# A change to a kernel

A Trainium2 kernel in raw Bass. Each change is traced through the code before it is run; then its result is given, and at the end why.

## The inputs

From the reference program:

~~~python
kernel_name = 'mk_flamingo_gated_d1_seqx_r4_d9e327'
~~~

The reference program's inputs, by name, type and shape:

~~~text
x: float32 [16, 512, 256]
ctx_512: float32 [16, 64, 128]
g_xattn: float32 [1]
g_ffn: float32 [1]
L0_xattn_Wk: float32 [256, 256]
L0_xattn_bk: float32 [256]
L0_xattn_Wq: float32 [256, 256]
L0_xattn_bq: float32 [256]
L0_xattn_Wv: float32 [256, 256]
L0_xattn_bv: float32 [256]
L0_xattn_Wck: float32 [128, 256]
L0_xattn_bck: float32 [256]
L0_xattn_Wcq: float32 [256, 256]
L0_xattn_bcq: float32 [256]
L0_xattn_Wcv: float32 [128, 256]
L0_xattn_bcv: float32 [256]
L0_xattn_Wp: float32 [256, 256]
L0_xattn_bp: float32 [256]
L0_ffn_router_w: float32 [256, 16]
L0_ffn_router_bias: float32 [16]
L0_ffn_expert_gate_w: float32 [15, 256, 128]
L0_ffn_expert_up_w: float32 [15, 256, 128]
L0_ffn_expert_down_w: float32 [15, 128, 256]
L0_ffn_conv_w: float32 [128, 256, 3]
L0_ffn_shared_up_w: float32 [256, 128]
L0_ffn_shared_down_w: float32 [128, 256]
~~~

## The kernel

This version passes the check below. Parts that the changes do not touch are left out, as marked.

~~~python
from contextlib import ExitStack
import concourse.bass as bass
from concourse import mybir
ALU = mybir.AluOpType
ACT = mybir.ActivationFunctionType
F32 = mybir.dt.float32
BF16 = mybir.dt.bfloat16
I32 = mybir.dt.int32
U32 = mybir.dt.uint32
AX = mybir.AxisListType.X
P = 128
HEAD_GROUP = 4
BIG = 1.0e30
EPS = 1e-5
PARTS = {
    "pro": (False, False, True), "first": (False, True, True), "mid": (True, True, True),
    "last": (True, True, False), "post": (True, False, False),
}
class Events:
# ... lines 20 to 23 left out
    def start(self, kind, b):
        n = {k: len(self.names(k)) for k in PARTS}
        if kind == "pro":
            return self.credit
        if kind == "first":
            return self.credit + n["pro"]
        if kind == "mid":
            return self.credit + n["pro"] + n["first"] + (b - 1) * n["mid"]
        end = self.credit + n["pro"] + n["first"] + (self.last_batch - 1) * n["mid"]
        return end if kind == "last" else end + n["last"]
    def upto(self, kind, b, name):
        return self.start(kind, b) + self.names(kind).index(name) + 1
    def slot(self, kind, name, ring):
        before = self.start(kind, 1) - self.credit
        return (before + self.names(kind).index(name)) % ring
ROUTE_UNITS = {(0, 12): ("rT", 0), (0, 13): ("rT", 1), (0, 14): ("rT", 2), (0, 15): ("rT", 3), (0, 17): ("rl",), (1, 9): ("rk",)}
ROUTE_STEPS = {(0, 0): "stats", (0, 2): "aggregate", (0, 10): "normalise", (0, 18): "max", (0, 19): "shift", (0, 22): "sum",
               (1, 0): "invert", (1, 1): "probs", (1, 2): "top", (1, 3): "index", (1, 4): "as float",
# ... lines 42 to 50 stand in the diff
    H, D = 16, C // 16
    E, N = router_w.shape[1], B * T
    KC, QT = C // P, T // P
    HU = H // KC
    ALLC = 3 * T + TC
    Q0, CQ0, K0, KC0 = 0, T, 2 * T, 3 * T
    STACK, MROWS = 6 * D, 3
    SCALE = 1.0 / D ** 0.5
    RING = 3
# ... lines 60 to 62 left out
    PT_SLOT = {n: i for i, n in enumerate(GROUP[2:])}
# ... lines 64 to 71 left out
    def scalar_units(kind):
        prev, cur, nxt = PARTS[kind]
        out = []
        for c in range(KC):
            if nxt and c == 0:
                out += [("xT", t) for t in range(QT)]
            if nxt:
# ... lines 79 to 90 left out
    def vector_units(kind):
        prev, cur, nxt = PARTS[kind]
# ... lines 93 to 105 left out
        if nxt:
# ... lines 107 to 109 left out
        out += slots(1, ("sm", 0), nxt, prev)
        if cur:
            out += [("tU", 1, 0, "x"), ("tU", 1, 0, "s")]
        if nxt:
            out += [("sm", 0, k) for k in range(SM_MID, NSM)]
        return out
    def of_current(names):
        return lambda kind: names if PARTS[kind][1] else []
    def of_next(names):
        return lambda kind: names if PARTS[kind][2] else []
    LB = B - 1
# ... lines 121 to 124 left out
    YADD = Events(lambda kind: ([(1, 1)] if PARTS[kind][0] else []) + ([(0, 0), (0, 1), (1, 0)] if PARTS[kind][1] else []),
                  LB, credit=4)
    SPLIT = Events(of_next([0, 1]), LB)
    MSPLIT = Events(of_current([0, 1]), LB)
    LN = Events(of_next([0]), LB)
    scr = nc.dram_tensor("qk_scratch", (KC, 3, P, ALLC), BF16, kind="Internal").ap()
    mscr = nc.dram_tensor("max_scratch", (KC, 3, HU * 2 * T), BF16, kind="Internal").ap()
    with ExitStack() as st:
        def sb(name, shape, dt=F32):
            return st.enter_context(nc.sbuf_tensor(name, shape, dt))
# ... lines 135 to 164 left out
        q32 = sb("q32", [P, ALLC])
        parts = sb("parts", [P, 3, ALLC], BF16)
# ... lines 167 to 185 left out
        before, ones = sb("before", [P, P], BF16), sb("ones", [P, P], BF16)
# ... lines 187 to 202 left out
        raw = {n: pt[0][:, i, :].rearrange("p (k c) -> p k c", k=KC) for i, n in enumerate(("q", "cq", "k"))}
        raw_ck = pt[0][:, 3, 0:C]
        passed = sem("passed")
        weights_in = sem("weights_in")
# ... lines 207 to 219 left out
        split_done = sem("split_done")
        h_ready = sem("h_ready")
        r_ready = sem("r_ready")
        m_ready = sem("m_ready")
# ... lines 224 to 248 left out
        def over_batches(eng, body):
            body("pro", 0)
            body("first", 0)
# ... lines 252 to 256 left out
        def _(sp):
# ... lines 258 to 264 left out
            def write_parts(kind, b, c):
                sp.wait_ge(split_done, SPLIT.upto(kind, b, c))
                if kind != "pro":
                    sp.wait_ge(stack_in[c], (b + 1) * 7 * 16)
                sp.dma_start(scr[c].rearrange("s p t -> p s t"), parts[:, :, :]).then_inc(scr_written, 16)
            def read_stack(kind, b, c):
                sp.wait_ge(scr_written, 16 * SPLIT.upto(kind, b, c))
# ... lines 272 to 275 left out
                at = 0
                for n in (3, 2, 1):
                    sp.dma_start(stack[c][at:at + n * D, :, 0:K0], rows[0:n * D, :, 0:K0]).then_inc(stack_in[c], 16)
                    at += n * D
                at = 0
                for first, n in ((0, 2), (0, 2), (0, 1), (2, 1)):
                    sp.dma_start(stack[c][at:at + n * D, :, K0:ALLC],
                                 rows[first * D:(first + n) * D, :, K0:ALLC]).then_inc(stack_in[c], 16)
                    at += n * D
# ... lines 285 to 292 left out
            wnat = {"q": W["Wq"], "cq": W["Wcq"], "k": W["Wk"]}
            for n, w in wnat.items():
                sp.dma_start(raw[n], w.rearrange("(k p) c -> p k c", p=P)).then_inc(weights_in, 16)
            sp.dma_start(raw_ck, W["Wck"]).then_inc(weights_in, 16)
            sp.dma_start(wv[:, :, :], W["Wv"].rearrange("(k p) c -> p k c", p=P)).then_inc(weights_in, 16)
            sp.dma_start(wcv[:, :], W["Wcv"]).then_inc(weights_in, 16)
            for i, n in enumerate(("bq", "bcq", "bk", "bck")):
                sp.dma_start(bias_rows[2 * i:2 * i + 2, :], W[n].rearrange("(c p) -> c p", p=P)).then_inc(weights_in, 16)
            for c in range(KC):
                for t in range(QT):
                    sp.dma_start(bv[:, c, t, :], W["bv"][c * P:(c + 1) * P].partition_broadcast(P)).then_inc(weights_in, 16)
            sp.dma_start(bcv[:, :], W["bcv"].partition_broadcast(P)).then_inc(weights_in, 16)
            sp.dma_start(bpg[:, :], W["bp"].partition_broadcast(P)).then_inc(weights_in, 16)
            sp.dma_start(gate[:, :], g_xattn.partition_broadcast(P)).then_inc(weights_in, 16)
            sp.dma_start(wp[:, :, :], W["Wp"].rearrange("(k p) c -> p k c", p=P)).then_inc(weights_in, 16)
# ... lines 308 to 314 left out
            def body(kind, b, two_ahead=True):
                prev, cur, nxt = PARTS[kind]
                if cur:
                    max_rows(kind, b, 0)
                if nxt and two_ahead:
                    sp.wait_ge(xn_ready, LN.upto(kind, b, 0))
                    load_x(1 if kind == "pro" else b + 2)
                elif nxt:
                    sp.wait_ge(xn_ready, LN.upto(kind, b, 0))
                    load_x(B - 1)
                if nxt and two_ahead:
                    sp.wait_ge(scalar_filled, SU.upto(kind, b, ("xT", QT - 1)))
# ... lines 327 to 330 left out
                if nxt:
# ... lines 332 to 344 left out
                if nxt:
# ... lines 346 to 348 left out
            body("first", 0)
            with sp.Fori(1, B - 2) as b:
                body("mid", b)
            body("mid", B - 2, two_ahead=False)
# ... lines 353 to 355 left out
        def _(pool):
# ... lines 357 to 394 left out
            def scatter(b, i):
# ... lines 396 to 398 left out
                pool.indirect_dma_start(
                    out=lists[:, :], out_offset=bass.IndirectOffsetOnAxis(ap=slot[:, i:i + 1], axis=0),
                    in_=tokens[:, i % QT:i % QT + 1], in_offset=None).then_inc(scattered, 16)
            def rstd_of(n):
                pool.wait_ge(mv_ready, n)
                pool.sem_inc(passed, 1)
                pool.tensor_scalar(rstd[:, :], mv[:, :, 1], EPS, None, ALU.add).then_inc(rstd_step, 1)
                pool.wait_ge(rstd_step, n)
                pool.tensor_tensor(rstd[:, :], rstd[:, :], half[:, :], ALU.pow).then_inc(rstd_ready, 1)
            def split_max(kind, b, c):
# ... lines 409 to 414 left out
                h, m, l = (mparts[:, :, i, :] for i in range(3))
                pool.tensor_copy(h, src).then_inc(msplit_step, 1)
                pool.wait_ge(msplit_step, 3 * n - 2)
                pool.tensor_tensor(mres[:, :, :], src, h, ALU.subtract).then_inc(msplit_step, 1)
                pool.wait_ge(msplit_step, 3 * n - 1)
                pool.sem_inc(passed, 1)
                pool.tensor_copy(m, mres[:, :, :]).then_inc(msplit_step, 1)
                pool.wait_ge(msplit_step, 3 * n)
# ... lines 423 to 428 stand in the diff
                    if name[0] == "X":
                        continue
                    s = PT_SLOT[name]
                    pool.wait_ge(scalar_drained, SU.upto(kind, b, ("st", c, len(GROUP) * g + k)))
                    pool.sem_inc(passed, 1)
                    if name[0] == "A":
                        v, pat = pt[g][:, s, 0:P], [[1, P]]
                    else:
# ... lines 437 to 446 left out
            def body(kind, b):
                prev, cur, nxt = PARTS[kind]
                for c in range(KC):
                    if cur:
                        split_max(kind, b, c)
                    if kind == "pro" and c == 0:
                        rstd_of(1)
                    if prev and c == 0:
                        add_cross(kind, b, 1, 1)
                        pool.wait_ge(xr_in, b * 16)
                        for t in range(QT):
                            last = pool.tensor_tensor(xr[:, t, :], xr[:, t, :], bpg[:, :], ALU.add)
                        last.then_inc(xres_ready, 1)
                    if cur and c == 1:
                        add_cross(kind, b, 0, 1)
                    if prev and c == 0:
# ... lines 463 to 469 stand in the diff
                        add_cross(kind, b, c, 0)
                    elif prev:
                        for g in range(2):
                            for i in SCATTERS.get((c, g), ()):
                                scatter(b, i)
            pool.wait_ge(setup_vec, 7)
            pool.wait_ge(y_added, 4)
            pool.wait_ge(route_vec, 6)
# ... lines 478 to 483 left out
        def _(act):
            act.wait_ge(weights_in, 16 * NW)
# ... lines 486 to 491 left out
            def transposed(kind, b):
                for t in range(QT):
                    act.wait_ge(scalar_filled, SU.upto(kind, b, ("xT", t)))
                    ps = bank(kind, ("xT", t))
# ... lines 496 to 499 left out
            def projected(kind, b, c):
                n = SPLIT.upto(kind, b, c)
                if n > 1 if kind == "pro" else True:
                    act.wait_ge(split_done, n - 1)
                for i, (at, w) in enumerate(((Q0, T), (CQ0, T), (K0, T), (KC0, TC))):
                    act.wait_ge(scalar_filled, SU.upto(kind, b, ("proj", c, i)))
                    act.activation(q32[:, at:at + w], bank(kind, ("proj", c, i))[:, 0:w], ACT.Identity,
                                   bias=bias[:, 2 * i + c:2 * i + c + 1]).then_inc(scalar_drained, 1)
            def split_part(kind, b, c, part, quarter):
                n = SPLIT.upto(kind, b, c)
                if quarter == 0 and part == 0:
# ... lines 511 to 513 left out
                if part == 1:
                    act.wait_ge(r_ready, 4 * n - 3 + quarter)
                cols = slice(quarter * ALLC // 4, (quarter + 1) * ALLC // 4)
                act.activation(parts[:, part, cols], q32[:, cols], ACT.Copy).then_inc(m_ready if part else h_ready, 1)
            def unnormalised(kind, b, w, c, g):
# ... lines 519 to 522 left out
                elif PARTS[kind][0]:
# ... lines 524 to 536 left out
            def body(kind, b):
                prev, cur, nxt = PARTS[kind]
                for c in range(KC):
                    if nxt and c == 0:
                        transposed(kind, b)
                    if nxt:
                        projected(kind, b, c)
                    if cur:
                        for k in range(NST):
                            exponentials(kind, b, c, k)
                            for part, first in enumerate((SPLIT_H, SPLIT_M)):
                                if nxt and k in range(first, first + 8, 2):
                                    split_part(kind, b, c, part, (k - first) // 2)
# ... lines 550 to 556 left out
                    elif nxt:
                        for part in range(2):
                            for quarter in range(4):
                                split_part(kind, b, c, part, quarter)
# ... lines 561 to 564 left out
        def _(dve):
            dve.memset(zeros[:, :], 0).then_inc(route_vec, 1)
            dve.wait_ge(weights_in, 16 * NW)
            for i, n in enumerate(("q", "cq", "k")):
# ... lines 569 to 575 left out
            dve.tensor_scalar(wp[:, :, :], wp[:, :, :], gate[:, 0:1], None, ALU.mult).then_inc(setup_vec, 1)
            dve.tensor_scalar(bpg[:, :], bpg[:, :], gate[:, 0:1], None, ALU.mult).then_inc(y_added, 4)
# ... lines 578 to 609 left out
            def ln_apply(n):
                dve.wait_ge(rstd_ready, n)
                for t in range(QT):
                    last = dve.tensor_scalar(xn[:, t, :], xt[:, t, :], mv[:, t, 0:1], rstd[:, t:t + 1],
                                             ALU.subtract, ALU.mult)
# ... lines 615 to 631 left out
            def link(ins):
                chained[0] += 1
                ins.then_inc(route_step, 1)
            def linked(b):
                dve.wait_ge(route_step, (b - 1) * CHAIN + chained[0])
            def route_step_of(kind, b, what):
# ... lines 638 to 650 left out
                elif what == "normalise":
                    dve.wait_ge(rstd2_ready, b)
                    for t in range(QT):
                        last = dve.tensor_scalar(xn2[:, t, :], xr[:, t, :], mv2[:, t, 0:1], rstd2[:, t:t + 1],
                                                 ALU.subtract, ALU.mult)
# ... lines 656 to 668 left out
                elif what == "shift":
                    linked(b)
                    dve.tensor_tensor(logit[:, :, :], logit[:, :, :], m4[:, :].unsqueeze(2).to_broadcast(bc),
                                      ALU.subtract).then_inc(logits_shifted, 1)
# ... lines 673 to 678 left out
                elif what == "probs":
                    linked(b)
                    link(dve.tensor_tensor(prob[:, :, :], prob[:, :, :], z4[:, :].unsqueeze(2).to_broadcast(bc), ALU.mult))
# ... lines 682 to 693 left out
                elif what == "as float":
# ... lines 695 to 704 left out
                elif what == "both":
                    linked(b)
                    dve.tensor_tensor(both[:, :, :], hot[0][:, :, :], hot[1][:, :, :], ALU.add).then_inc(hot_ready, 1)
                    dve.tensor_scalar(wid2[:, :, :], topf[:, :, :], float(E - 1), gate2[:, 0:1], ALU.is_equal, ALU.mult)
                    link(dve.reciprocal(s4[:, :], s4[:, :]))
                elif what == "weigh":
                    linked(b)
                    link(dve.tensor_tensor(w2[:, :, :], top[:, :, 0:2], s4[:, :].unsqueeze(2).to_broadcast([P, QT, 2]),
                                           ALU.mult))
# ... lines 714 to 720 left out
                elif what == "identity":
                    linked(b)
                    link(dve.tensor_tensor(wid2[:, :, :], w2[:, :, :], wid2[:, :, :], ALU.mult))
                elif what == "weights":
                    linked(b)
                    link(dve.tensor_reduce(keep["identity"][:, bass.ds((b - 1) * QT, QT)], wid2[:, :, :], axis=AX,
                                           op=ALU.add))
                    link(dve.scalar_tensor_tensor(out=keep["weight"][:, bass.ds((b - 1) * QT, QT), :], in0=w2[:, :, :],
                                                  scalar=gate2[:, 0:1], in1=wid2[:, :, :], op0=ALU.mult,
                                                  op1=ALU.subtract))
                elif what == "at":
                    dve.wait_ge(vector_drained, VU.upto(kind, b, ("rk",)))
                    for k in range(2):
                        link(dve.tensor_tensor(hot[k][:, :, :], hot[k][:, :, :], place[:, :, :], ALU.mult))
                elif what == "slots":
                    linked(b)
                    for k in range(2):
                        last = dve.tensor_reduce(slotf[:, k, :], hot[k][:, :, :], axis=AX, op=ALU.add)
                    link(last)
                    dve.wait_ge(scattered, 16 * (2 * QT * b - 2))
                    link(dve.tensor_copy(tokens[:, :], tok[:, :]))
                    assert chained[0] == CHAIN, chained
                else:
                    linked(b)
# ... lines 745 to 761 stand in the diff
                        ln_stats(LN.upto(kind, b, 0) + 1)
                    if PARTS[kind][2] and (c, k) == LN_ROWS:
                        dve.wait_ge(scalar_filled, SU.upto(kind, b, ("xT", QT - 1)))
# ... lines 765 to 773 stand in the diff
                                route_step_of(kind, b, table[c, k])
            def maxima(kind, b, c, ks):
                for k in ks:
                    what, qt, h, n = MAXU[k]
                    ps = filled(kind, b, ("sm", c, k))
                    if what == "cross":
                        src, dst = ps[:, :].rearrange("p (h t) -> p h t", t=TC), nmax[c][:, qt, :, 1]
                    else:
# ... lines 782 to 788 left out
            def normalise(kind, b, c, g):
                n = 2 * YADD.upto(kind, b, (c, g)) - 2 * YADD.credit
                h = HU * c + HEAD_GROUP * g
                for w, dst in (("x", yc[g][:, :, :, :]), ("s", y[:, :, h:h + HEAD_GROUP, :])):
# ... lines 793 to 797 left out
                    dve.tensor_tensor(dst, ps[:, :, :, 0:D], recip[w][:, :, :].unsqueeze(3).to_broadcast([P, QT, HEAD_GROUP, D]),
                                      ALU.mult).then_inc(vector_drained, 1)
# ... lines 800 to 807 left out
            def body(kind, b):
                prev, cur, nxt = PARTS[kind]
# ... lines 810 to 821 left out
                for c in range(KC):
                    other = 1 - c
                    if c == 1:
                        if nxt:
# ... lines 826 to 829 left out
                    work = cur if c == 0 else nxt
# ... lines 831 to 840 left out
        def _(pe):
# ... lines 842 to 874 left out
            def transpose_inputs(kind, b):
                pe.wait_ge(xn_ready, LN.upto(kind, b, 0))
                pe.wait_ge(ctx_in, 32 * LN.upto(kind, b, 0))
                for t in range(QT):
                    ps = claim_s(kind, b, ("xT", t))
# ... lines 880 to 884 left out
            def transpose_sums(kind, b, c, g):
                for w in ("x", "s"):
                    ps = claim_v(kind, b, ("tU", c, g, w))
                    pe.wait_ge(pv_drained, PV.upto(kind, b, (w, c, g)) if PARTS[kind][1] and not (c, g) == (1, 1)
# ... lines 889 to 963 left out
            def route_unit(kind, b, name):
# ... lines 965 to 976 left out
                else:
                    pe.wait_ge(hot_ready, b)
                    for t in range(QT + 1):
                        srcs = [(before, t)] if t < QT else []
                        srcs += [(ones, u) for u in range(t)]
                        for i, (m, u) in enumerate(srcs):
# ... lines 983 to 985 left out
            def main(kind, b, c):
                prev, cur, nxt = PARTS[kind]
                work = cur if c == 0 else nxt
                other = 1 - c
                if work:
                    pe.wait_ge(stack_in[other], 16 * 7 * (b + 1 if c == 0 else LN.upto(kind, b, 0)))
# ... lines 992 to 1032 left out
            def body(kind, b):
                prev, cur, nxt = PARTS[kind]
                if cur:
                    value_products(kind, b, 1)
                if nxt:
# ... lines 1038 to 1042 left out
                if nxt:
                    pe.wait_ge(scalar_drained, SU.upto(kind, b, ("xT", QT - 1)))
# ... lines 1045 to 1047 left out
                if nxt:
                    projections(kind, b, 0, (1, 2, 3))
                if prev:
                    output_projection(kind, b)
                main(kind, b, 0)
                if nxt:
                    value_products(kind, b, 0)
                if cur:
                    transpose_sums(kind, b, 0, 1)
                    transpose_max(kind, b, 1)
                if nxt:
# ... lines 1059 to 1065 stand in the diff
    ER, C, I = W["expert_gate_w"].shape
    E = ER + 1
    KC = C // P
    NT = expert_tiles(N, ER)
    xn_rows, lists, results = sc["xn_rows"], sc["lists"], sc["results"]
    with ExitStack() as st:
        def sb(name, shape, dt=F32):
            return st.enter_context(nc.sbuf_tensor(name, shape, dt))
        def ps(name):
            return st.enter_context(nc.psum_tensor(name, [P, 512], F32))
# ... lines 1076 to 1083 stand in the diff
        ends = [sb(f"ends{i}", [P, E]) for i in range(2)]
        num_i, num = sb("num_i", [1, NT], I32), sb("num", [1, NT])
        ge = sb("ge", [1, NT, ER])
        jump = sb("jump", [P, E])
        spare_row = sb("spare_row", [P, 1])
        row = keep["row"][:, :, :].rearrange("p b t -> p (b t)")
        ROWS = row.shape[1]
        past = sb("past", [P, ROWS, ER])
        back = sb("back", [P, ROWS])
        jumps = sb("jumps", [1, NT, ER])
        expert, offset = sb("expert", [1, NT]), sb("offset", [1, NT])
        NSTEP = NT + 4
        table = sb("table", [1, NSTEP, 4], I32)
        rows_i = sb("rows_i", [1, NT], I32)
        idx = [sb(f"idx{r}", [P, 1], I32) for r in range(LANES)]
        xg = [sb(f"xg{r}", [P, C]) for r in range(LANES)]
        xT = [sb(f"xTe{r}", [P, KC, P]) for r in range(2)]
        sg = [sb(f"sg{r}", [P, I]) for r in range(2)]
        hh = [sb(f"hh{r}", [P, I]) for r in range(2)]
        hT = [sb(f"hT{r}", [P, P]) for r in range(2)]
        yo = [sb(f"yo{r}", [P, C]) for r in range(LANES)]
        psX = [ps(f"psX{r}") for r in range(2)]
        psGU = [ps(f"psGU{r}") for r in range(2)]
        psH = [ps(f"psH{r}") for r in range(2)]
        psY = [ps(f"psY{r}") for r in range(2)]
        weights_in, pool_setup, table_step, table_ready = sem("c_weights"), sem("c_pool"), sem("table_step"), sem("table_ready")
# ... lines 1110 to 1112 left out
        xT_filled, xT_drained = sem("cxT_filled"), sem("cxT_drained")
        gu_filled, silu_ready, h_ready = sem("cgu_filled"), sem("silu_ready"), sem("ch_ready")
        hT_filled, hT_drained = sem("hT_filled"), sem("hT_drained")
        y_filled, y_drained = sem("cy_filled"), sem("cy_drained")
        y_saved = [sem(f"cy_saved{r}") for r in range(LANES)]
        block = st.enter_context(nc.Block())
        @block.sync
        def _(sp):
# ... lines 1121 to 1127 stand in the diff
            def fetch(i, r, k):
                if not isinstance(k, int) or k > 0:
                    sp.wait_ge(x_in[r], 16 * k)
                row = sp.value_load(rows_i[0:1, bass.ds(i, 1)], min_val=0, max_val=ER * N)
                sp.dma_start(idx[r][:, :], lists[bass.ds(row, P), :]).then_inc(idx_in[r], 16)
            def save(i, r):
                sp.wait_ge(y_drained, i + 1)
                sp.dma_start(results.rearrange("(n p) c -> n p c", p=P)[i], yo[r][:, :]).then_inc(y_saved[r], 16)
# ... lines 1136 to 1138 left out
            with sp.Fori(2, NT // LANES) as k:
# ... lines 1140 to 1142 left out
            for i in range(NT - LAG, NT):
                save(i, i % LANES)
            for r in range(LANES):
                sp.wait_ge(y_saved[r], 16 * NT // LANES)
        @block.gpsimd
        def _(pool):
            pool.memset(ident[:, :], 0.0).then_inc(pool_setup, 1)
            pool.memset(table[:, :, :], 0).then_inc(pool_setup, 1)
            pool.iota(num_i[:, :], pattern=[[1, NT]], base=0, channel_multiplier=0).then_inc(pool_setup, 1)
# ... lines 1152 to 1156 left out
            def gather(r, k):
                if not isinstance(k, int) or k > 0:
                    pool.wait_ge(xT_filled, (k - 1) * LANES + r + 1)
                pool.wait_ge(idx_in[r], 16 * (k + 1))
                pool.sem_inc(passed, 1)
                pool.indirect_dma_start(out=xg[r][:, :], out_offset=None, in_=xn_rows[:, :],
                                        in_offset=bass.IndirectOffsetOnAxis(ap=idx[r][:, 0:1], axis=0)).then_inc(x_in[r], 16)
            for r in range(LANES):
                gather(r, 0)
            with pool.Fori(1, NT // LANES) as k:
                for r in range(LANES):
                    gather(r, k)
        def over_tiles(eng, step):
            for j in range(LANES):
                step(j, j, [j >= s for s in range(4)])
            with eng.Fori(1, NT // LANES) as k:
                for r in range(LANES):
                    step(k * LANES + r, r, [True] * 4)
            for j in range(NT, NT + 3):
                step(j, j % LANES, [j - s < NT for s in range(4)])
        @block.scalar
        def _(act):
            def step(j, r, on):
                if on[0]:
                    act.wait_ge(xT_filled, j + 1)
                    if not isinstance(j, int) or j >= 2:
                        act.wait_ge(gu_filled, j - 1)
                    act.activation(xT[r % 2][:, :, :].rearrange("p k t -> p (k t)"), psX[r % 2][:, 0:C],
                                   ACT.Copy).then_inc(xT_drained, 1)
                if on[1]:
                    q = (r - 1) % 2
                    act.wait_ge(gu_filled, j)
                    if not isinstance(j, int) or j >= 3:
                        act.wait_ge(h_ready, j - 2)
                    act.activation(sg[q][:, :], psGU[q][:, 0:I], ACT.Silu).then_inc(silu_ready, 1)
                if on[3]:
                    q = (r - 3) % 2
                    act.wait_ge(y_filled, j - 2)
                    lane = (r - 3) % LANES
                    if not isinstance(j, int) or j - 3 >= LANES:
                        act.wait_ge(y_saved[lane], rounds(j, r) * 16)
                    act.activation(yo[lane][:, :], psY[q][:, 0:C], ACT.Copy).then_inc(y_drained, 1)
# ... lines 1199 to 1205 stand in the diff
            for r in range(LANES):
                step(LANES + r, r, [True] * 4)
            with act.Fori(2, NT // LANES) as k:
                round_of[0] = k
                for r in range(LANES):
                    step(k * LANES + r, r, [True] * 4)
            for j in range(NT, NT + 3):
                step(j, j % LANES, [j - s < NT for s in range(4)])
        @block.vector
        def _(dve):
            n = [0]
            def link(ins):
                n[0] += 1
                ins.then_inc(table_step, 1)
                dve.wait_ge(table_step, n[0])
# ... lines 1221 to 1223 left out
            link(dve.tensor_tensor(tiles[:, :], counts, starts, ALU.subtract))
            link(dve.tensor_scalar(tiles[:, :], tiles[:, :], float(P - 1), None, ALU.add))
# ... lines 1226 to 1234 left out
            link(dve.scalar_tensor_tensor(out=jump[:, :], in0=tiles[:, :], scalar=-float(P), in1=jump[:, :],
                                          op0=ALU.mult, op1=ALU.add))
            bc = [1, NT, ER]
            link(dve.tensor_tensor(ge[:, :, :], num[:, :].unsqueeze(2).to_broadcast(bc),
                                   ends[src][0:1, 0:ER].unsqueeze(1).to_broadcast(bc), ALU.is_ge))
            link(dve.tensor_tensor(jumps[:, :, :], ge[:, :, :], jump[0:1, 0:ER].unsqueeze(1).to_broadcast(bc), ALU.mult))
            link(dve.tensor_reduce(expert[:, :], ge[:, :, :], axis=AX, op=ALU.add))
            link(dve.tensor_reduce(offset[:, :], jumps[:, :, :], axis=AX, op=ALU.add))
            link(dve.scalar_tensor_tensor(out=offset[:, :], in0=num[:, :], scalar=float(P), in1=offset[:, :],
                                          op0=ALU.mult, op1=ALU.add))
# ... lines 1245 to 1252 stand in the diff
            link(dve.tensor_tensor(past[:, :, :], past[:, :, :], jump[:, 0:ER].unsqueeze(1).to_broadcast(bc), ALU.mult))
            link(dve.tensor_reduce(back[:, :], past[:, :, :], axis=AX, op=ALU.add))
            link(dve.tensor_scalar(spare_row[:, :], ends[src][:, ER - 1:ER], float(P), None, ALU.mult))
            link(dve.tensor_tensor(back[:, :], row, back[:, :], ALU.subtract))
            link(dve.tensor_scalar(row, back[:, :], spare_row[:, 0:1], None, ALU.min))
            def step(j, r, on):
                if on[1]:
                    q = (r - 1) % 2
# ... lines 1261 to 1263 left out
                    dve.tensor_tensor(hh[q][:, :], sg[q][:, :], psGU[q][:, I:2 * I], ALU.mult).then_inc(h_ready, 1)
                if on[2]:
                    q = (r - 2) % 2
                    dve.wait_ge(hT_filled, j - 1)
                    if not isinstance(j, int) or j >= 4:
                        dve.wait_ge(y_filled, j - 3)
                    dve.tensor_copy(hT[q][:, :], psH[q][:, 0:P]).then_inc(hT_drained, 1)
            over_tiles(dve, step)
        @block.tensor
        def _(pe):
# ... lines 1274 to 1285 stand in the diff
                    k = j if isinstance(j, int) else None
                    pe.wait_ge(x_in[r], 16 * (j // LANES + 1) if k is not None else 16 * (round_of[0] + 1))
                    for c in range(KC):
                        last = pe.transpose(psX[r % 2][:, c * P:(c + 1) * P], xg[r][:, c * P:(c + 1) * P], ident[:, :])
                    last.then_inc(xT_filled, 1)
                if on[1]:
                    q = (r - 1) % 2
                    pe.wait_ge(xT_drained, j)
# ... lines 1294 to 1302 stand in the diff
                    if not isinstance(j, int) or j >= 4:
                        pe.wait_ge(hT_drained, j - 3)
                    pe.transpose(psH[q][:, 0:P], hh[q][:, :], ident[:, :]).then_inc(hT_filled, 1)
                if on[3]:
                    q = (r - 3) % 2
# ... lines 1308 to 1315 stand in the diff
            for r in range(LANES):
                step(LANES + r, r, [True] * 4)
            with pe.Fori(2, NT // LANES) as k:
                round_of[0] = k
                for r in range(LANES):
                    step(k * LANES + r, r, [True] * 4)
            for j in range(NT, NT + 3):
                step(j, j % LANES, [j - s < NT for s in range(4)])
def combine_phase(nc, x1s, g_ffn, W, sc, keep, out):
    B, T, C = out.shape
    QT, KC = T // P, C // P
    I = W["shared_up_w"].shape[1]
    TAPS = W["conv_w"].shape[2]
    PAD = TAPS - 1
    xn_rows, results = sc["xn_rows"], sc["results"]
    with ExitStack() as st:
        def sb(name, shape, dt=F32):
            return st.enter_context(nc.sbuf_tensor(name, shape, dt))
# ... lines 1334 to 1341 left out
        at = [sb(f"at{i}", [P, QT, C]) for i in range(2)]
        xn = [sb(f"d_xn{i}", [P, QT, C]) for i in range(2)]
        xT = sb("d_xT", [P, KC, PAD + T])
        th, h = sb("th", [P, T]), sb("hsh", [P, T])
        conv_raw = sb("conv_raw", [P, C, TAPS])
        conv = sb("conv", [P, KC, TAPS, I])
        up = sb("shared_up", [P, KC, I])
# ... lines 1349 to 1358 left out
        xT_filled, xT_drained = sem("d_xT_filled"), sem("d_xT_drained")
        gu_filled, tanh_ready, silu_ready, h_ready = sem("d_gu"), sem("tanh_ready"), sem("silu_gate"), sem("d_h_ready")
        down_filled, term_added, done = sem("down_filled"), sem("term_added"), sem("d_done")
# ... lines 1362 to 1366 left out
        def over_batches(eng, body):
            body("pro", 0, 0)
            body("first", 0, 0)
            with eng.Fori(0, (B - 2) // 2) as i:
                body("mid", 2 * i + 1, 1)
                body("mid", 2 * i + 2, 0)
            body("last", B - 1, 1)
        def flags(kind):
            return kind != "pro", kind != "last"
        def after(kind, b):
            return 0 if kind == "pro" else b + 1
        def loads(b, par):
# ... lines 1379 to 1399 stand in the diff
            for i in range(2):
                body(B - 2 + i, i, False)
            for i in range(2):
                sp.wait_ge(saved[i], 16 * B // 2)
        @block.gpsimd
        def _(pool):
            pool.memset(ident[:, :], 0.0).then_inc(pool_setup, 1)
            pool.memset(xT[:, :, 0:PAD], 0.0).then_inc(pool_setup, 1)
# ... lines 1408 to 1410 left out
            with pool.Fori(0, B // 2) as k:
                for i in range(2):
                    pool.wait_ge(rows_ready, 2 * k + i + 1)
                    pool.sem_inc(passed, 1)
                    for m in range(2):
                        for t in range(QT):
                            c = m * QT + t
                            pool.indirect_dma_start(
                                out=got[i][:, m, t, :], out_offset=None, in_=results[:, :],
                                in_offset=bass.IndirectOffsetOnAxis(ap=rows[i][:, c:c + 1], axis=0)).then_inc(got_in[i], 16)
        @block.scalar
        def _(act):
            act.wait_ge(loaded, 16 * NL)
            act.activation(gate[:, :], gate[:, :], ACT.Tanh).then_inc(gate_ready, 1)
            def body(kind, b, par):
                cur, nxt = flags(kind)
                n = after(kind, b)
                if cur:
                    act.wait_ge(gu_filled, b + 1)
                    if kind != "first":
                        act.wait_ge(h_ready, b)
                    act.activation(th[:, :], psG[:, :], ACT.Tanh, scale=0.5).then_inc(tanh_ready, 1)
                if nxt:
                    for k in range(KC):
                        act.wait_ge(xT_filled, 2 * n + k + 1)
                        act.activation(xT[:, k, PAD:], psT[k][:, :], ACT.Copy).then_inc(xT_drained, 1)
            over_batches(act, body)
        @block.vector
        def _(dve):
            dve.wait_ge(gate_ready, 1)
            dve.tensor_scalar(down[:, :], down[:, :], gate[:, 0:1], 0.5, ALU.mult, ALU.mult).then_inc(vec_setup, 1)
            dve.wait_ge(pe_setup, 1)
            for k in range(KC):
                dve.tensor_copy(conv[:, k, :, :].rearrange("p a i -> p (a i)"), psT[k][:, 0:TAPS * I]).then_inc(vec_setup, 1)
            def rows_of(b, i):
                dve.tensor_copy(w[i][:, 0, :], keep["identity"][:, bass.ds(b * QT, QT)])
                dve.tensor_copy(w[i][:, 1:3, :], keep["weight"][:, bass.ds(b * QT, QT), :].rearrange("p t k -> p k t"))
                dve.tensor_copy(rows[i][:, :].rearrange("p (m t) -> p m t", m=2),
                                keep["row"][:, bass.ds(b * 2, 2), :]).then_inc(rows_ready, 1)
            def term(i, m, src):
                for t in range(QT):
                    last = dve.scalar_tensor_tensor(out=at[i][:, t, :], in0=src[:, t, :], scalar=w[i][:, m, t:t + 1],
                                                    in1=at[i][:, t, :], op0=ALU.mult, op1=ALU.add)
                last.then_inc(term_added, 1)
            def body(b, par, two_ahead):
                dve.wait_ge(rows_ready, b + 1)
                dve.wait_ge(x1_in[par], loads(b, par))
                dve.wait_ge(xn_in[par], loads(b, par))
                term(par, 0, xn[par])
                dve.wait_ge(tanh_ready, b + 1)
                dve.scalar_tensor_tensor(out=h[:, :], in0=th[:, :], scalar=1.0, in1=psG[:, :],
                                         op0=ALU.add, op1=ALU.mult).then_inc(silu_ready, 1)
                dve.wait_ge(silu_ready, b + 1)
                dve.tensor_tensor(h[:, :], h[:, :], psU[:, :], ALU.mult).then_inc(h_ready, 1)
                dve.wait_ge(got_in[par], 2 * QT * loads(b, par))
                for m in range(2):
                    dve.wait_ge(term_added, 3 * b + m + 1)
                    term(par, m + 1, got[par][:, m, :, :])
                dve.wait_ge(term_added, 3 * b + 3)
                if two_ahead:
                    rows_of(b + 2, par)
                for i in range(2):
                    dve.wait_ge(down_filled, 2 * b + i + 1)
                    d = at[par][:, 2 * i:2 * i + 2, :].rearrange("p t c -> p (t c)")
# ... lines 1475 to 1483 left out
        def _(pe):
            pe.wait_ge(loaded, 16 * NL)
            pe.wait_ge(pool_setup, 3)
            for k in range(KC):
                for a in range(TAPS):
                    last = pe.transpose(psT[k][:, a * I:(a + 1) * I], conv_raw[:, k * P:(k + 1) * P, a], ident[:, :])
            last.then_inc(pe_setup, 1)
            pe.wait_ge(vec_setup, 1 + KC)
            def body(kind, b, par):
                cur, nxt = flags(kind)
                n = after(kind, b)
                if cur:
                    pe.wait_ge(xT_drained, 2 * n)
                    if kind != "first":
                        pe.wait_ge(h_ready, b)
                    for a in range(TAPS):
                        for k in range(KC):
                            pe.matmul(psG[:, :], conv[:, k, a, :], xT[:, k, a:a + T], start=(a == 0 and k == 0),
                                      stop=(a == TAPS - 1 and k == KC - 1))
                    for k in range(KC):
                        last = pe.matmul(psU[:, :], up[:, k, :], xT[:, k, PAD:], start=(k == 0), stop=(k == KC - 1))
                    last.then_inc(gu_filled, 1)
                if nxt:
                    q = 1 - par if cur else 0
                    pe.wait_ge(xn_in[q], loads(n, q))
                    for k in range(KC):
                        for t in range(QT):
                            last = pe.transpose(psT[k][:, t * P:(t + 1) * P], xn[q][:, t, k * P:(k + 1) * P], ident[:, :])
                        last.then_inc(xT_filled, 1)
                if cur:
                    pe.wait_ge(h_ready, b + 1)
                    if kind != "first":
# ... lines 1516 to 1522 left out
def flamingo_gated_block(nc, x, ctx_512, g_xattn, g_ffn, Wk, bk, Wq, bq, Wv, bv, Wck, bck, Wcq, bcq, Wcv, bcv, Wp, bp,
                         router_w, router_bias, expert_gate_w, expert_up_w, expert_down_w, conv_w, shared_up_w,
                         shared_down_w, out):
    B, T, C = x.shape
    N, QT, E = B * T, T // P, router_w.shape[1]
    attention = dict(Wk=Wk, bk=bk, Wq=Wq, bq=bq, Wv=Wv, bv=bv, Wck=Wck, bck=bck, Wcq=Wcq, bcq=bcq, Wcv=Wcv, bcv=bcv,
                     Wp=Wp, bp=bp)
    ffn = dict(router_w=router_w, router_bias=router_bias, expert_gate_w=expert_gate_w, expert_up_w=expert_up_w,
               expert_down_w=expert_down_w, conv_w=conv_w, shared_up_w=shared_up_w, shared_down_w=shared_down_w)
    def dram(name, shape, dt=F32):
        return nc.dram_tensor(name, shape, dt, kind="Internal").ap()
# ... lines 1534 to 1553 left out
def kernel(**inputs):
# ... lines 1555 to 1564 left out
    for i, (shape, dtype) in enumerate(_OUTS):
# ... lines 1566 to 1570 left out
~~~

## The check

Each version is built for the chip and then run in the instruction-level simulator with its race detector on. The run must end, and the outputs must be finite and agree with the reference within bounds. A version can fail by a data race, a semaphore race, a deadlock, NaN or inf, wrong values, a read of memory that it has not written, or a refusal by the build. The simulator fills memory that was never written with NaN and refuses most reads of bytes that still belong to an earlier tile. The race detector takes semaphore waits and drains, with what follows from them, as order. Queue order serves between TensorE's matmuls and transposes, except in the row-tile case below; on another engine it does not order a compute instruction's write after an earlier compute instruction's read, whatever the distance. It also counts as data races, when nothing orders them, two engines on one PSUM bank and 32-partition quadrant, reads included; two matmuls from different row tiles of one tiling mode into one bank and quadrant; and two Pool instructions in which different Q7 cores both read or both write the same 16 partitions, the cores being counted from each operand's start partition. A wait on an engine's compute instruction covers its earlier compute instructions. Most reads of SBUF or PSUM bytes last written under another tensor's name are refused, padding included.

## Change 1, to the kernel above

~~~diff
--- before.py
+++ after.py
@@ -42,9 +42,8 @@
                (1, 5): "hot", (1, 6): "both", (1, 7): "weigh", (1, 8): "identity", (1, 10): "weights", (1, 11): "at",
                (1, 12): "slots", (1, 13): "keep"}
 ROUTE_EXP = 20
-LN_SUMS, LN_ROWS = (1, 9), (1, 17)
-SPLIT_H, SPLIT_M = 1, 5
-SUBTRACT_H, SUBTRACT_M = 3, 7
+LN_SUMS, LN_ROWS = (1, 15), (1, 22)
+SPLIT_H, SPLIT_M, SUBTRACT_H = 1, 5, 3
 def attention_phase(nc, x, ctx, g_xattn, W, x1s, g_ffn, router_w, router_bias, xn_rows, lists, keep):
     B, T, C = x.shape
     TC, CC = ctx.shape[1:]
@@ -423,6 +422,8 @@
                 pool.tensor_tensor(l, mres[:, :, :], m, ALU.subtract).then_inc(msplit_done, 1)
             def mask_group(kind, b, c, g):
                 for k, name in enumerate(GROUP):
+                    if k == 7 and (c, g) == (1, 1) and PARTS[kind][2]:
+                        rstd_of(LN.upto(kind, b, 0) + 1)
                     if k in (3, 4, 5) and PARTS[kind][0]:
                         for i in SCATTERS.get((c, g), ())[k - 3:k - 2]:
                             scatter(b, i)
@@ -463,7 +464,10 @@
                         route_rstd(b)
                     if cur:
                         mask_group(kind, b, c, 0)
-                    if nxt and c == 1:
+                    if nxt:
+                        pool.wait_ge(m_ready, 4 * SPLIT.upto(kind, b, c))
+                        pool.tensor_tensor(parts[:, 2, :], q32[:, :], parts[:, 1, :], ALU.subtract).then_inc(split_done, 1)
+                    if nxt and not cur and c == 1:
                         rstd_of(LN.upto(kind, b, 0) + 1)
                     if cur:
                         mask_group(kind, b, c, 1)
@@ -745,17 +749,11 @@
                     dve.tensor_scalar(tok[:, :], tok[:, :], float(T), None, ALU.add)
                     dve.tensor_copy(keep["row"][:, bass.ds((b - 1) * 2, 2), :], slotf[:, :, :])
                     dve.tensor_copy(slot[:, :], slotf[:, :, :].rearrange("p k t -> p (k t)")).then_inc(slot_ready, 1)
-            def subtract_part(kind, b, c, part, quarter):
+            def subtract_part(kind, b, c, quarter):
                 n = SPLIT.upto(kind, b, c)
                 cols = slice(quarter * ALLC // 4, (quarter + 1) * ALLC // 4)
-                if part == 0:
-                    dve.wait_ge(h_ready, 4 * n - 3 + quarter)
-                    dve.tensor_tensor(q32[:, cols], q32[:, cols], parts[:, 0, cols], ALU.subtract).then_inc(r_ready, 1)
-                else:
-                    dve.wait_ge(m_ready, 4 * n - 3 + quarter)
-                    ins = dve.tensor_tensor(parts[:, 2, cols], q32[:, cols], parts[:, 1, cols], ALU.subtract)
-                    if quarter == 3:
-                        ins.then_inc(split_done, 1)
+                dve.wait_ge(h_ready, 4 * n - 3 + quarter)
+                dve.tensor_tensor(q32[:, cols], q32[:, cols], parts[:, 0, cols], ALU.subtract).then_inc(r_ready, 1)
             def maxima_and_route(kind, b, c, other, work):
                 for k in range(SM_MID):
                     if PARTS[kind][2] and (c, k) == LN_SUMS:
@@ -765,9 +763,8 @@
                         ln_apply(LN.upto(kind, b, 0) + 1)
                     if work:
                         maxima(kind, b, other, (k,))
-                    for part, first in enumerate((SUBTRACT_H, SUBTRACT_M)):
-                        if PARTS[kind][2] and k in range(first, first + 8, 2):
-                            subtract_part(kind, b, c, part, (k - first) // 2)
+                    if PARTS[kind][2] and k in range(SUBTRACT_H, SUBTRACT_H + 8, 2):
+                        subtract_part(kind, b, c, (k - SUBTRACT_H) // 2)
                     if PARTS[kind][0]:
                         for table in (ROUTE_UNITS, ROUTE_STEPS):
                             if (c, k) in table:
@@ -1059,7 +1056,7 @@
                     projections(kind, b, 1, (0, 1, 2, 3))
                 main(kind, b, 1)
             over_batches(pe, body)
-LANES = 4
+LANES = 8
 def expert_tiles(N, ER):
     return (2 * N // P + ER + LANES) // LANES * LANES
 def expert_phase(nc, W, sc, keep, N):
@@ -1076,8 +1073,10 @@
         def sem(name):
             return st.enter_context(nc.semaphore(name))
         passed = sem("passed_expert")
-        wgu = sb("wgu", [P, ER, KC, 2, I])
-        wd = sb("wd", [P, ER, C])
+        ALLW = KC * 2 * I + C
+        weights = sb("weights", [P, ER, ALLW])
+        wgu = weights[:, :, 0:KC * 2 * I].rearrange("p e (k m i) -> p e k m i", k=KC, m=2)
+        wd = weights[:, :, KC * 2 * I:]
         ident = sb("ident3", [P, P])
         tiles = sb("tiles", [P, E])
         tiles_i = sb("tiles_i", [P, E], I32)
@@ -1121,7 +1120,7 @@
             for k in range(KC):
                 for m, n in enumerate(("expert_gate_w", "expert_up_w")):
                     sp.dma_start(wgu[:, :, k, m, :], W[n][:, k * P:(k + 1) * P, :].rearrange("e p i -> p e i")).then_inc(weights_in, 16)
-            sp.dma_start(wd[:, :, :], W["expert_down_w"].rearrange("e i c -> i e c")).then_inc(weights_in, 16)
+            sp.dma_start(wd, W["expert_down_w"].rearrange("e i c -> i e c")).then_inc(weights_in, 16)
             sp.wait_ge(rows_ready, 1)
             sp.wait_ge(table_ready, 1)
             LAG = 2 * LANES
@@ -1199,7 +1198,7 @@
             def rounds(j, r):
                 if isinstance(j, int):
                     return (j - 3) // LANES
-                return round_of[0] if r == 3 else round_of[0] - 1
+                return round_of[0] if r >= 3 else round_of[0] - 1
             round_of = [None]
             for j in range(LANES):
                 step(j, j, [j >= s for s in range(4)])
@@ -1245,8 +1244,8 @@
             link(dve.tensor_scalar(offset[:, :], offset[:, :], float(ER * N), None, ALU.min))
             link(dve.tensor_scalar(expert[:, :], expert[:, :], float(ER - 1), None, ALU.min))
             dve.tensor_copy(rows_i[:, :], offset[:, :]).then_inc(rows_ready, 1)
-            link(dve.tensor_scalar(table[:, 1:NT + 1, 0], expert[:, :], float(KC * 2 * I), None, ALU.mult))
-            dve.tensor_scalar(table[:, 3:NT + 3, 1], expert[:, :], float(C), None, ALU.mult).then_inc(table_ready, 1)
+            link(dve.tensor_scalar(table[:, 1:NT + 1, 0], expert[:, :], float(ALLW), None, ALU.mult))
+            dve.tensor_scalar(table[:, 3:NT + 3, 1], expert[:, :], float(ALLW), None, ALU.mult).then_inc(table_ready, 1)
             bc = [P, ROWS, ER]
             link(dve.tensor_tensor(past[:, :, :], row.unsqueeze(2).to_broadcast(bc),
                                    starts[:, 1:E].unsqueeze(1).to_broadcast(bc), ALU.is_ge))
@@ -1274,12 +1273,13 @@
             pe.wait_ge(weights_in, 16 * 5)
             pe.wait_ge(pool_setup, 5)
             pe.wait_ge(table_ready, 1)
-            wgu_flat = wgu[:, :, :, :, :].rearrange("p e k m i -> p (e k m i)")
-            wd_flat = wd[:, :, :].rearrange("p e c -> p (e c)")
+            flat = weights[:, :, :].rearrange("p e w -> p (e w)")
+            def lookup(j, column):
+                return pe.value_load(table[0:1, bass.ds(j, 1), column], min_val=0, max_val=(ER - 1) * ALLW)
+            at = [None] * LANES
             def step(j, r, on):
-                if on[1] or on[3]:
-                    at = pe.value_load(table[0:1, bass.ds(j, 1), 0], min_val=0, max_val=(ER - 1) * KC * 2 * I)
-                    down_at = pe.value_load(table[0:1, bass.ds(j, 1), 1], min_val=0, max_val=(ER - 1) * C)
+                if r == 0:
+                    at[0] = lookup(j, 0)
                 if on[0]:
                     if not isinstance(j, int) or j >= 2:
                         pe.wait_ge(xT_drained, j - 1)
@@ -1294,9 +1294,11 @@
                     if not isinstance(j, int) or j >= 3:
                         pe.wait_ge(h_ready, j - 2)
                     for c in range(KC):
-                        last = pe.matmul(psGU[q][:, 0:2 * I], xT[q][:, c, :], wgu_flat[:, bass.ds(at + c * 2 * I, 2 * I)],
+                        last = pe.matmul(psGU[q][:, 0:2 * I], xT[q][:, c, :], flat[:, bass.ds(at[r] + c * 2 * I, 2 * I)],
                                          start=(c == 0), stop=(c == KC - 1))
                     last.then_inc(gu_filled, 1)
+                if on[3]:
+                    down_at = at[r - 2] if r >= 2 else lookup(j, 1)
                 if on[2]:
                     q = (r - 2) % 2
                     pe.wait_ge(h_ready, j - 1)
@@ -1308,8 +1310,10 @@
                     pe.wait_ge(hT_drained, j - 2)
                     if not isinstance(j, int) or j >= 5:
                         pe.wait_ge(y_drained, j - 4)
-                    pe.matmul(psY[q][:, 0:C], hT[q][:, :], wd_flat[:, bass.ds(down_at, C)], start=True,
+                    pe.matmul(psY[q][:, 0:C], hT[q][:, :], flat[:, bass.ds(down_at + KC * 2 * I, C)], start=True,
                               stop=True).then_inc(y_filled, 1)
+                if r < LANES - 1:
+                    at[r + 1] = lookup(j + 1, 0)
             round_of = [None]
             for j in range(LANES):
                 step(j, j, [j >= s for s in range(4)])
@@ -1379,21 +1383,28 @@
             return 8 * (b - par) + 16
         @block.sync
         def _(sp):
-            def load(b, par):
+            def load_xn(b, par):
                 sp.dma_start(xn[par][:, :, :], xn_rows.rearrange("(b t p) c -> b p t c", p=P, t=QT)[b]).then_inc(xn_in[par], 16)
+            def load_x1(b, par):
                 sp.dma_start(at[par][:, :, :], x1s[b].rearrange("(t p) c -> p t c", p=P)).then_inc(x1_in[par], 16)
             def body(b, par, two_ahead):
+                if two_ahead:
+                    sp.wait_ge(xT_filled, 2 * b + 2)
+                    sp.wait_ge(term_added, 3 * b + 1)
+                    load_xn(b + 2, par)
                 sp.wait_ge(done, 2 * b + 2)
                 sp.dma_start(out[b].rearrange("(t p) c -> p t c", p=P), at[par][:, :, :]).then_inc(saved[par], 16)
                 if two_ahead:
                     sp.wait_ge(saved[par], loads(b, par))
-                    load(b + 2, par)
+                    load_x1(b + 2, par)
             sp.dma_start(conv_raw[:, :, :], W["conv_w"]).then_inc(loaded, 16)
-            load(0, 0)
+            load_xn(0, 0)
+            load_x1(0, 0)
             sp.dma_start(up[:, :, :], W["shared_up_w"].rearrange("(k p) i -> p k i", p=P)).then_inc(loaded, 16)
             sp.dma_start(down[:, :], W["shared_down_w"]).then_inc(loaded, 16)
             sp.dma_start(gate[:, :], g_ffn.partition_broadcast(P)).then_inc(loaded, 16)
-            load(1, 1)
+            load_xn(1, 1)
+            load_x1(1, 1)
             with sp.Fori(0, B // 2 - 1) as i:
                 body(2 * i, 0, True)
                 body(2 * i + 1, 1, True)
~~~

### Trace

1. The hunks, in order:
 - Constants: `LN_SUMS, LN_ROWS` go from (1,9),(1,17) to (1,15),(1,22); `SUBTRACT_M` goes.
 - `mask_group`: `rstd_of` is called at k == 7 of (1,1) when nxt.
 - Pool body: waits `m_ready`, one whole-width subtraction into `parts[:, 2, :]`, increments `split_done`; the old `rstd_of` site stays only for nxt and not cur.
 - Vector `subtract_part`: only the first residual in `q32`, `r_ready`; its caller loses the part loop.
 - `LANES` 4 to 8: idx, xg, yo, per-lane semaphores, `NT`.
 - `weights` replaces `wgu` and `wd`; the `wd` load follows.
 - ScalarE `rounds`: r == 3 becomes r >= 3.
 - `table` columns both scaled by `ALLW`.
 - TensorE `flat`, `lookup`, `at[r]`, `down_at`.
 - Combine SP: `load` split into `load_xn` (early) and `load_x1`.

2. Pool subtraction, data before it. Could it read `q32` or `parts[:,1]` too early? With n = `SPLIT.upto`, it waits `m_ready` 4n. ScalarE increments that four times per n; the last part-1 quarter waits `r_ready` 4n-3+3 = 4n, so all four Vector residuals are in. Within a quarter, `act.activation(parts[:, part, cols], ...)` reads the settled `q32`. SP's `split_done` wait covers all three parts transitively. Closed.

3. Overwrites after it. The next writer of `q32` is `projected`, which waits `split_done` n-1, now Pool's completion. The next writes of `parts[:,0]` and `parts[:,1]` come after that in ScalarE, and Vector's next `q32` write waits `h_ready` of that ScalarE work. `parts[:,2]` is still being read by the scratch DMA: what orders it? The guard for part 0, quarter 0 stands in lines 511 to 513, left out. The old Vector write reached any such guard through `m_ready`, and the new Pool write uses the same semaphore at a value at least as late. No new exposure is printed. The counts match too: one `split_done` per c when nxt, as `SPLIT` lists [0, 1].

4. Legality. fp32 minus bf16 into bf16 on Pool in SBUF has the operand shape of `pool.tensor_tensor(l, mres[:, :, :], m, ...)` in `split_max`. All operands start at partition 0, so each Q7 core stays on its own 16 partitions. No PSUM operand is involved. Closed.

5. Can Pool and ScalarE wait in a circle? At c, Pool has finished `mask_group(c,0)` and waits for ScalarE k = 5+6 = 11. ScalarE up to 11 needs scores from TensorE and `r_ready` from Vector k = 3,5,7,9. Vector up to 9 needs the route's `rstd2_ready`, which Pool issues before `mask_group(0,0)`. Masks of (c,1) feed the products of group 1. The interior of `main` is left out, but nothing printed places group-1 products before score unit 11. In the prologue Pool waits `m_ready` 4, then 8; ScalarE for c=1 waits `split_done` 1, already given. No cycle.

6. SP waits `split_done` in `write_parts`. Could Pool need SP first? Pool needs `xr_in` and the maximum rows. Vector's route reads xr after Pool's bias addition, and the scores needed for `m_ready` use the maximum rows, so both dependencies already preceded the old `split_done`. Closed.

7. LayerNorm move. Is (1,22) ever reached? `ROUTE_STEPS` has (0,22) in the same `range(SM_MID)`, so SM_MID is at least 23. Does Pool's k == 7 exist? `NST` must pass ScalarE's k = 11 for the old four `SPLIT_M` quarters to finish; with two groups, `NST` from 12 up gives a `GROUP` longer than 6. `GROUP` itself is left out. For four heads at T=512 the triangular key tiles take 1280 columns each, ten banks, plus the two entries dropped by `GROUP[2:]`: 12. Thus k == 7 exists on that count.

8. LN cycle: Pool at (1,1), k=7 waits `mv_ready` from Vector (1,15). Vector before that passes "slots" (1,12), waiting `scattered` 16*(8b-2). Can that need a scatter after k=7? Scatters sit at k 3, 4, 5, ahead of k 7, and the slots for this batch are published only at (1,13), so the wait counts older ones. Vector at (1,22) waits `rstd_ready`, given at Pool k=7; Pool's `add_cross(1,0)` comes after. Each n is served once: prologue 1 and 2, first 3, mid b onward upto+1, last none. `mv` is rewritten only after Vector waited `rstd_ready`; `rstd` only after the next `mv_ready`, later than `ln_apply`. Closed.

9. Expert tiles: with 2N/P+ER = x, NT = (x+8)//8*8 is at least x+1, so a spare tile exists. Lane parity for the two-deep buffers holds as 8 is even. `16 * NT // LANES` is exact. `lists` and `results` are allocated in left-out lines, with `expert_tiles` the printed sizing function for `results`. The new SBUF is about 8 KiB per partition (four xg, four yo at 1 KiB, C=256), and `weights` equals the old two buffers; the total cannot be formed.

10. ScalarE `rounds`: tile j-3 in round k has r-3 >= 0 exactly for r = 3..7, giving k; r = 0..2 gives k-1. Sample j=16+5: tile 13, lane 5, one earlier save, but k=2? Recheck: j-3 = 18, lane 2, two earlier saves (tiles 2, 10), wait 32. Correct. r=1, j=17: tile 14, lane 6, one save, k-1=1. Correct.
 Does SP supply it? Saves lag 16 fetches; save(t-8) stands near fetch(t+8), which needs gather t, needing transpose t-8, already done when tile t drains. The SP loop lines are left out; nothing circular in what prints.

11. Table. Column 0 at j holds expert(j-1)*768 with KC=2, I=128; column 1 at j holds expert(j-3)*768. Step j uses `at[r]`: r=0 from lookup(j,0), else from the previous step's lookup(j+1,0). Down needs expert(j-3), which is column 0 at j-2, hence `at[r-2]` for r>=2; r = 0,1 read column 1. First trip j=3: `at[1]`, expert 0. Middle j=8: column 1 at 8, expert 5. Tail j=NT+2, r=2: `at[0]` from lookup(NT,0), expert NT-1. Correct. The largest index looked up is NT+3, below NSTEP = NT+4, zeroed by the Pool memset.

12. Offsets: the gate/up end is at most (ER-1)*768+512; down runs from +512 to +768 = ER*768. In bounds. `wgu` slices of `weights` are written by 4 DMAs and `wd` by 1; the wait is 16*5. Same name, all written. Are there too many registers? Lookups in a loop body are 10 against 8; in all 34 against 28 over the printed steps. How values are released is not printed, a residual risk only.

13. Combine: `load_xn(b+2, par)` overwrites `xn[par]`. Readers: TensorE transposes of b end at `xT_filled` 2b+2; Vector `term(par,0,...)` ends at `term_added` 3b+1. b=0: 2 and 1; b=1: 4 and 4. Both waits precede the load and both readers passed their `xn_in` waits, so increments cannot mix. `at[par]` is still reloaded only after `saved[par]`. No circle: transposes of b happen in body b-1, whose inputs were loaded by body b-2. Closed.

14. Weighing: no fault is met in the printed lines. The riskiest new access is Pool's write of `parts[:, 2, :]` and its read of `q32`, closed by `pool.wait_ge(m_ready, 4 * SPLIT.upto(kind, b, c))` before it and `act.wait_ge(split_done, n - 1)` after it. Remaining doubt sits with unseen unit ordering, a deadlock, and register count, a refusal. The forecast is a pass.

Verdict before the run: it passes the check (chance of passing: 85 in 100).

### Result

The version passed the check.

## Why change 1 passed

A near version failed with a data race:

~~~text
RaceCondition: Single-core race (core 0)
WRITE(yo1) without proper synchronization with prior op READ(yo1) that updates cy_saved1 to 32, but this WRITE only waited on cy_saved1 >= 16. The prior op is SDMA packets on HWDGE queue of SP (qSPDynamicHW) engines 0,1,2,3,4,5,6,7,8,9,10,11,12,13,14,15 (#485 on engine 0).
Prior Instruction I-5564 :  SP DMACopy out=[dt.float32@results_set:R[SP_tmp_5562][[256, 128], [1, 256]], R64[SP_bcreg1_lo:SP_bcreg1_hi]] in=[dt.float32@yo1_set:[[256, 128], [1, 256]], R64[SP_bcreg1_lo:SP_bcreg1_hi]] queue=qSPDynamicHW mode=Copy oob_is_err=True cce_op=AluOpType.bypass single_packet=False ant_dge_precooked=True  update:S[cy_saved1]+=16
[cut]
~~~

From that version to this one (the hunks that bear on the fault; 6 others are left out):

~~~diff
--- before.py
+++ after.py
@@ -1197,5 +1199,5 @@
                 if isinstance(j, int):
                     return (j - 3) // LANES
-                return round_of[0] if r == 3 else round_of[0] - 1
+                return round_of[0] if r >= 3 else round_of[0] - 1
             round_of = [None]
             for j in range(LANES):
~~~

The easiest place to break is reuse of the output buffers `yo[lane]` after `LANES` goes from 4 to 8. ScalarE writes tile j-3 into lane (r-3) % 8, after waiting `rounds(j, r) * 16` on that lane's `y_saved`.

In round k, the rows r = 3 to 7 belong to round k. Their lane has k earlier saves, and the rows r = 0 to 2 have k-1. `return round_of[0] if r >= 3 else round_of[0] - 1` gives exactly that. With four lanes, r == 3 was the only row of the first kind, so the old test was enough.

The near version kept `r == 3` with eight lanes. At k = 2, r = 4, j = 20, the tile is 17 and the lane is 1. Tiles 1 and 9 were saved from it before, so 32 is needed, but the wait was 16. The message says exactly this: `yo1`, a read that updates `cy_saved1` to 32, and a write that "only waited on cy_saved1 >= 16". Lane 0 (r = 3) was still right, which fits lane 1 being named.

The deciding rule is the race detector's: a compute engine's write needs a wait covering the SP DMA that still reads the buffer. It comes from the message. The Trainium skill's DMA page agrees that only the full increment shows a transfer finished. The merged weights and table lookups in the same diff do not touch this wait.

The trace in hindsight. The forecast was right. Step 10 decided it, by splitting r = 3..7 from r = 0..2. False steps:

Step 10, "tile 13, lane 5, one earlier save": j = 21 gives tile 18, lane 2, two earlier saves, as the same step then corrects.

Step 5, "Vector up to 9 needs the route's `rstd2_ready`": the printed wait is in "normalise", at (0, 10), after k = 9. The conclusion there stands.

Step 7, "`NST` from 12 up gives a `GROUP` longer than 6": with two groups of `len(GROUP)` units, 12 units give a `GROUP` of exactly 6, so this bound does not reach k == 7. Only the inferred count of 12 entries does.

Steps 3, 5, 6, 7, 8 and 10 leaned on left-out lines: the scratch guard, the inside of `main`, the XR and maximum rows, `GROUP` (12 entries was inferred), the scatter setup count and the SP loop. The pass settles, in the simulator, that these produce no race or hang, and that the 34 lookups of step 12 build. Chip behaviour is not run.

To carry over. When the number of rotating buffers grows, re-derive every wait count that singles out one row of the old rotation, such as `r == 3`, by computing tile, lane and earlier saves for a row beyond it in a looped round.
